# Moving the high/low split of the pick tables from TensorE and PSUM to a VectorE subtract, with new issue points for the high parts

A Trainium2 kernel in raw Bass, reviewed for correctness before it was run.

## The reference

~~~python
import numpy as np
import jax
import jax.numpy as jnp
def _softmax(x, axis=-1):
    return jax.nn.softmax(x, axis=axis)
def _gelu(x):
    return jax.nn.gelu(x, approximate=True)
def _silu(x):
    return jax.nn.silu(x)
def _sigmoid(x):
    return jax.nn.sigmoid(x)
def _layernorm(x, axis=-1, eps=1e-05):
    m = jnp.mean(x, axis=axis, keepdims=True)
    v = jnp.var(x, axis=axis, keepdims=True)
    return (x - m) / jnp.sqrt(v + eps)
def _scatter_add(tgt, idx, src, axis=0):
    return tgt.at[idx].add(src)
def _segment_sum(src, seg, n):
    return jax.ops.segment_sum(src, seg, n)
kernel_name = 'mk_dlrm_tower_d1_rec_r8_85b26d'
def setup_inputs(seed: int=0):
    np.random.seed(seed)
    _w = jnp.asarray
    def _rec_inputs():
        import jax
        import jax.numpy as jnp
        _tk = jax.random.key(seed)
        dense_ctx = jax.random.normal(jax.random.fold_in(_tk, 190), (2048, 16), jnp.float32)
        ids = jnp.stack([jax.random.randint(jax.random.fold_in(_tk, 200 + f), (2048,), 0, v, jnp.int32) for f, v in enumerate([1250, 1250, 12500, 12500, 1000, 1250, 12500, 1000, 1000, 12500, 1250, 1250, 1250, 1000, 1250, 1250, 1000, 1250, 1000, 1250, 1250, 12500, 1250, 12500, 1250, 12500, 1250, 12500, 1250, 1000, 1000, 1000])], axis=1)
        tbl_0 = 0.05 * jax.random.normal(jax.random.fold_in(_tk, 500 + 0), (1250, 256), jnp.float32)
        tbl_1 = 0.05 * jax.random.normal(jax.random.fold_in(_tk, 500 + 1), (1250, 256), jnp.float32)
        tbl_2 = 0.05 * jax.random.normal(jax.random.fold_in(_tk, 500 + 2), (12500, 256), jnp.float32)
        tbl_3 = 0.05 * jax.random.normal(jax.random.fold_in(_tk, 500 + 3), (12500, 256), jnp.float32)
        tbl_4 = 0.05 * jax.random.normal(jax.random.fold_in(_tk, 500 + 4), (1000, 256), jnp.float32)
        tbl_5 = 0.05 * jax.random.normal(jax.random.fold_in(_tk, 500 + 5), (1250, 256), jnp.float32)
        tbl_6 = 0.05 * jax.random.normal(jax.random.fold_in(_tk, 500 + 6), (12500, 256), jnp.float32)
        tbl_7 = 0.05 * jax.random.normal(jax.random.fold_in(_tk, 500 + 7), (1000, 256), jnp.float32)
        tbl_8 = 0.05 * jax.random.normal(jax.random.fold_in(_tk, 500 + 8), (1000, 256), jnp.float32)
        tbl_9 = 0.05 * jax.random.normal(jax.random.fold_in(_tk, 500 + 9), (12500, 256), jnp.float32)
        tbl_10 = 0.05 * jax.random.normal(jax.random.fold_in(_tk, 500 + 10), (1250, 256), jnp.float32)
        tbl_11 = 0.05 * jax.random.normal(jax.random.fold_in(_tk, 500 + 11), (1250, 256), jnp.float32)
        tbl_12 = 0.05 * jax.random.normal(jax.random.fold_in(_tk, 500 + 12), (1250, 256), jnp.float32)
        tbl_13 = 0.05 * jax.random.normal(jax.random.fold_in(_tk, 500 + 13), (1000, 256), jnp.float32)
        tbl_14 = 0.05 * jax.random.normal(jax.random.fold_in(_tk, 500 + 14), (1250, 256), jnp.float32)
        tbl_15 = 0.05 * jax.random.normal(jax.random.fold_in(_tk, 500 + 15), (1250, 256), jnp.float32)
        tbl_16 = 0.05 * jax.random.normal(jax.random.fold_in(_tk, 500 + 16), (1000, 256), jnp.float32)
        tbl_17 = 0.05 * jax.random.normal(jax.random.fold_in(_tk, 500 + 17), (1250, 256), jnp.float32)
        tbl_18 = 0.05 * jax.random.normal(jax.random.fold_in(_tk, 500 + 18), (1000, 256), jnp.float32)
        tbl_19 = 0.05 * jax.random.normal(jax.random.fold_in(_tk, 500 + 19), (1250, 256), jnp.float32)
        tbl_20 = 0.05 * jax.random.normal(jax.random.fold_in(_tk, 500 + 20), (1250, 256), jnp.float32)
        tbl_21 = 0.05 * jax.random.normal(jax.random.fold_in(_tk, 500 + 21), (12500, 256), jnp.float32)
        tbl_22 = 0.05 * jax.random.normal(jax.random.fold_in(_tk, 500 + 22), (1250, 256), jnp.float32)
        tbl_23 = 0.05 * jax.random.normal(jax.random.fold_in(_tk, 500 + 23), (12500, 256), jnp.float32)
        tbl_24 = 0.05 * jax.random.normal(jax.random.fold_in(_tk, 500 + 24), (1250, 256), jnp.float32)
        tbl_25 = 0.05 * jax.random.normal(jax.random.fold_in(_tk, 500 + 25), (12500, 256), jnp.float32)
        tbl_26 = 0.05 * jax.random.normal(jax.random.fold_in(_tk, 500 + 26), (1250, 256), jnp.float32)
        tbl_27 = 0.05 * jax.random.normal(jax.random.fold_in(_tk, 500 + 27), (12500, 256), jnp.float32)
        tbl_28 = 0.05 * jax.random.normal(jax.random.fold_in(_tk, 500 + 28), (1250, 256), jnp.float32)
        tbl_29 = 0.05 * jax.random.normal(jax.random.fold_in(_tk, 500 + 29), (1000, 256), jnp.float32)
        tbl_30 = 0.05 * jax.random.normal(jax.random.fold_in(_tk, 500 + 30), (1000, 256), jnp.float32)
        tbl_31 = 0.05 * jax.random.normal(jax.random.fold_in(_tk, 500 + 31), (1000, 256), jnp.float32)
        _rk = jax.random.fold_in(_tk, 7)
        W_top1 = 0.0441942 * jax.random.normal(jax.random.fold_in(_tk, 801), (512, 512), jnp.float32)
        W_top2 = 0.0441942 * jax.random.normal(jax.random.fold_in(_tk, 802), (512, 256), jnp.float32)
        W_top3 = 0.0625 * jax.random.normal(jax.random.fold_in(_tk, 803), (256, 1), jnp.float32)
        b_top1 = jnp.zeros((512,), jnp.float32)
        b_top2 = jnp.zeros((256,), jnp.float32)
        return (dense_ctx, ids, tbl_0, tbl_1, tbl_2, tbl_3, tbl_4, tbl_5, tbl_6, tbl_7, tbl_8, tbl_9, tbl_10, tbl_11, tbl_12, tbl_13, tbl_14, tbl_15, tbl_16, tbl_17, tbl_18, tbl_19, tbl_20, tbl_21, tbl_22, tbl_23, tbl_24, tbl_25, tbl_26, tbl_27, tbl_28, tbl_29, tbl_30, tbl_31, W_top1, b_top1, W_top2, b_top2, W_top3)
    dense_ctx, ids, tbl_0, tbl_1, tbl_2, tbl_3, tbl_4, tbl_5, tbl_6, tbl_7, tbl_8, tbl_9, tbl_10, tbl_11, tbl_12, tbl_13, tbl_14, tbl_15, tbl_16, tbl_17, tbl_18, tbl_19, tbl_20, tbl_21, tbl_22, tbl_23, tbl_24, tbl_25, tbl_26, tbl_27, tbl_28, tbl_29, tbl_30, tbl_31, W_top1, b_top1, W_top2, b_top2, W_top3 = _rec_inputs()
    def _L0_rec_setup():
        import jax, jax.numpy as jnp
        import numpy as np
        B, N, D = (1024, 32, 256)
        key = jax.random.key(seed)
        x = jax.random.normal(key, (B, N, D), dtype=jnp.float32)
        return {'x': x}
    _L0_rec_all = _L0_rec_setup()
    _L0_rec_in = {k: v for k, v in _L0_rec_all.items() if k in ()}
    del _L0_rec_all
    return {'dense_ctx': dense_ctx, 'ids': ids, 'tbl_0': tbl_0, 'tbl_1': tbl_1, 'tbl_2': tbl_2, 'tbl_3': tbl_3, 'tbl_4': tbl_4, 'tbl_5': tbl_5, 'tbl_6': tbl_6, 'tbl_7': tbl_7, 'tbl_8': tbl_8, 'tbl_9': tbl_9, 'tbl_10': tbl_10, 'tbl_11': tbl_11, 'tbl_12': tbl_12, 'tbl_13': tbl_13, 'tbl_14': tbl_14, 'tbl_15': tbl_15, 'tbl_16': tbl_16, 'tbl_17': tbl_17, 'tbl_18': tbl_18, 'tbl_19': tbl_19, 'tbl_20': tbl_20, 'tbl_21': tbl_21, 'tbl_22': tbl_22, 'tbl_23': tbl_23, 'tbl_24': tbl_24, 'tbl_25': tbl_25, 'tbl_26': tbl_26, 'tbl_27': tbl_27, 'tbl_28': tbl_28, 'tbl_29': tbl_29, 'tbl_30': tbl_30, 'tbl_31': tbl_31, 'W_top1': W_top1, 'b_top1': b_top1, 'W_top2': W_top2, 'b_top2': b_top2, 'W_top3': W_top3}
def reference(dense_ctx, ids, tbl_0, tbl_1, tbl_2, tbl_3, tbl_4, tbl_5, tbl_6, tbl_7, tbl_8, tbl_9, tbl_10, tbl_11, tbl_12, tbl_13, tbl_14, tbl_15, tbl_16, tbl_17, tbl_18, tbl_19, tbl_20, tbl_21, tbl_22, tbl_23, tbl_24, tbl_25, tbl_26, tbl_27, tbl_28, tbl_29, tbl_30, tbl_31, W_top1, b_top1, W_top2, b_top2, W_top3):
    import jax
    import jax.numpy as jnp
    def _L0_rec_ref(x):
        import jax, jax.numpy as jnp
        import numpy as np
        B, N, D = (1024, 32, 256)
        b, n, d = x.shape
        iu, ju = jnp.triu_indices(n, k=1)
        dots = jnp.einsum('bnd,bmd->bnm', x, x)
        return dots[:, iu, ju]
    e = jnp.stack([tbl_0[ids[:, 0]], tbl_1[ids[:, 1]], tbl_2[ids[:, 2]], tbl_3[ids[:, 3]], tbl_4[ids[:, 4]], tbl_5[ids[:, 5]], tbl_6[ids[:, 6]], tbl_7[ids[:, 7]], tbl_8[ids[:, 8]], tbl_9[ids[:, 9]], tbl_10[ids[:, 10]], tbl_11[ids[:, 11]], tbl_12[ids[:, 12]], tbl_13[ids[:, 13]], tbl_14[ids[:, 14]], tbl_15[ids[:, 15]], tbl_16[ids[:, 16]], tbl_17[ids[:, 17]], tbl_18[ids[:, 18]], tbl_19[ids[:, 19]], tbl_20[ids[:, 20]], tbl_21[ids[:, 21]], tbl_22[ids[:, 22]], tbl_23[ids[:, 23]], tbl_24[ids[:, 24]], tbl_25[ids[:, 25]], tbl_26[ids[:, 26]], tbl_27[ids[:, 27]], tbl_28[ids[:, 28]], tbl_29[ids[:, 29]], tbl_30[ids[:, 30]], tbl_31[ids[:, 31]]], axis=1)
    z = _L0_rec_ref(e)
    z = z.reshape(z.shape[0], -1)
    h = jnp.concatenate([z, dense_ctx], axis=1)
    h = jnp.maximum(h @ W_top1 + b_top1, 0.0)
    h = jnp.maximum(h @ W_top2 + b_top2, 0.0)
    y = h @ W_top3
    return y
_drawn_inputs = setup_inputs
def setup_inputs(seed=0):
    import zlib
    import numpy as np
    out = dict(_drawn_inputs(seed))
    spreads = {'b_top1': (0.0, 0.1), 'b_top2': (0.0, 0.1)}
    factors = {}
    for name, (base, spread) in spreads.items():
        noise = np.random.default_rng([zlib.crc32(name.encode()), seed]).standard_normal(out[name].shape)
        drawn = base * np.exp(spread * noise) if base else spread * noise
        out[name] = jnp.asarray(drawn.astype(out[name].dtype))
    for name, factor in factors.items():
        out[name] = (out[name] * factor).astype(out[name].dtype)
    return out
~~~

## The kernel before

This version passed the check below.

~~~python
from contextlib import ExitStack
import concourse.bass as bass
from concourse import mybir
F32 = mybir.dt.float32
F32R = mybir.dt.float32r
I32 = mybir.dt.int32
U32 = mybir.dt.uint32
ALU = mybir.AluOpType
ACT = mybir.ActivationFunctionType
P = 128
N_FIELDS = 32
QUAD = P // N_FIELDS
PICKS = 4
FPU = 4
SPG = P // FPU
BLOCK = 64
GROUP = 256
def dlrm_tower(nc, index_t, base_t, pick_ids, pick_tables, dense_t, table, w1_t, b1_t, w2, b2_t, w3_t, out):
    D = table.shape[1]
    ND = dense_t.shape[1]
    H1, H2 = w2.shape
    HALVES = D // P
    ALL = N_FIELDS // FPU
    UNITS = (N_FIELDS - PICKS) // FPU
    SUBS = BLOCK // SPG
    GATHERS = ALL * SUBS
    BLOCKS = index_t.shape[1] // GATHERS
    FQ, TQ = BLOCK // QUAD, P // QUAD
    TILES = BLOCKS // 2
    BPG = GROUP // BLOCK
    JOBS = PICKS * pick_ids.shape[0]
    M1C, M2C = H1 // P, H2 // P
    KC = N_FIELDS // QUAD
    V = pick_tables[0].shape[0]
    VC = 8
    VP = V // VC
    ROWS, COLS, TURNS = 8, 3, 3
    PIECES = VC * D // 512
    assert HALVES == 2 and ND <= N_FIELDS and VP * VC == V and VP <= P and BPG == PICKS == 4
    def units(t):
        return ALL if t < BPG else UNITS
    def unit(t, u):
        return ALL * min(t, BPG) + UNITS * max(t - BPG, 0) + u
    EARLY = 3 * N_FIELDS // 4
    LATE = N_FIELDS - EARLY
    def last_gathers(v):
        return [((2 * v + k) // UNITS, (2 * v + k) % UNITS) for k in range(SUBS)]
    def gram_parts(t):
        if t >= BLOCKS - 2:
            return {0: (0, FQ // 2), 1: (FQ // 2, FQ)}
        return {2: (0, 4), 3: (4, 8), 4: (8, 12), 5: (12, 16)} if t % 2 == 1 else {1: (0, 6), 2: (6, 11), 3: (11, 16)}
    with ExitStack() as ctx:
        def sb(name, shape, dt=F32):
            return ctx.enter_context(nc.sbuf_tensor(name, shape, dt))
        def pb(name, shape):
            return ctx.enter_context(nc.psum_tensor(name, shape, F32))
        def sem(name):
            return ctx.enter_context(nc.semaphore(name))
        raw = sb("raw", [P, BLOCKS, GATHERS], U32)
        base = sb("base", [P, GATHERS], U32)
        index = sb("index", [P, BLOCKS, GATHERS], U32)
        rows = [sb(f"rows{r}", [P, SUBS, D]) for r in range(ROWS)]
        cols = [sb(f"cols{r}", [P, HALVES, BLOCK, N_FIELDS]) for r in range(COLS)]
        stage = [sb(f"stage{g}", [P, HALVES, GROUP, PICKS]) for g in range(2)]
        pairs = [sb(f"pairs{p}", [P, KC, P]) for p in range(2)]
        hidden1 = sb("hidden1", [P, M1C, P])
        hidden2 = sb("hidden2", [P, M2C, P])
        score = sb("score", [1, 2, P])
        w1_sb = sb("w1_sb", [P, KC, H1])
        w2_sb = sb("w2_sb", [P, M1C, H2])
        w3_sb = sb("w3_sb", [P, M2C])
        b1_sb = sb("b1_sb", [P, M1C])
        b2_sb = sb("b2_sb", [P, M2C])
        identity = sb("identity", [P, P])
        minus_identity = sb("minus_identity", [P, P], F32R)
        row_number = sb("row_number", [VP, VC])
        pick_id = [sb(f"pick_id{k}", [VP, 2, GROUP], I32) for k in range(2)]
        one_hot = [sb(f"one_hot{k}", [VP, VC, GROUP], F32R) for k in range(2)]
        table_raw = [flat[0:VP, :].rearrange("p (c d) -> p c d", c=VC) for flat in
                     [cols[COLS - 1][:, h, :, :].rearrange("p s f -> p (s f)") for h in range(HALVES)] +
                     [stage[1][:, :, :, :].rearrange("p h s j -> p (h s j)")] * 2]
        table_hi = sb("table_hi", [VP, PICKS, VC, D], F32R)
        table_lo = sb("table_lo", [VP, PICKS, VC, D], F32R)
        ps_turn = [pb(f"ps_turn{k}", [P, HALVES, BLOCK, FPU]) for k in range(TURNS)]
        ps_gram = [pb(f"ps_gram{k}", [P, FQ, N_FIELDS]) for k in range(2)]
        ps_l1 = pb("ps_l1", [P, M1C, P])
        ps_pick = pb("ps_pick", [P, HALVES, GROUP])
        ps_wide = pb("ps_wide", [P, 2 * GROUP])
        ps_ids = ps_wide[:, 0:GROUP]
        ps_late = ps_pick[:, :, :].rearrange("p h s -> p (h s)")
        ps_late_l2 = [ps_late[:, P * m:P * (m + 1)] for m in range(M2C)]
        ps_late_l3 = ps_late[0:1, 2 * P:3 * P]
        ps_last_l3 = ps_late[0:1, 3 * P:4 * P]
        ps_flat = [ps_turn[k][:, :, :, :].rearrange("p h s f -> p (h s f)") for k in range(TURNS)]
        ps_early_l1 = [ps_l1[:, 0, 0:QUAD * EARLY], ps_l1[:, 1, 0:QUAD * EARLY],
                       ps_ids[:, 0:QUAD * EARLY], ps_ids[:, P:P + QUAD * EARLY]]
        ps_last_l1 = [ps_flat[m // 2][:, P * (m % 2):P * (m % 2) + QUAD * LATE] for m in range(M1C)]
        ps_last_l2 = [ps_flat[2][:, P * m:P * m + QUAD * LATE] for m in range(M2C)]
        ps_low = [ps_l1[0:VP, :, :].rearrange("p m b -> p (m b)"), ps_pick[0:VP, :, :].rearrange("p h s -> p (h s)")]
        index_loaded = [sem(f"index_loaded{i}") for i in range(2)]
        index_ready = sem("index_ready")
        gathered = [sem(f"gathered{r}") for r in range(ROWS)]
        transposed, cols_ready = sem("transposed"), sem("cols_ready")
        gram_done, pairs_ready = sem("gram_done"), sem("pairs_ready")
        pairs_zeroed = sem("pairs_zeroed")
        dense_loaded = [sem(f"dense_loaded{p}") for p in range(2)]
        identity_zeroed, identity_ready, minus_ready = sem("identity_zeroed"), sem("identity_ready"), sem("minus_ready")
        numbers_ready = sem("numbers_ready")
        w1_loaded, w_loaded = sem("w1_loaded"), sem("w_loaded")
        ids_loaded, ids_spread = [sem(f"ids_loaded{k}") for k in range(2)], sem("ids_spread")
        table_loaded = [sem(f"table_loaded{j}") for j in range(PICKS)]
        hi_ready, low_done, lo_ready = sem("hi_ready"), sem("low_done"), sem("lo_ready")
        one_hot_ready, picked = sem("one_hot_ready"), sem("picked")
        stage_ready, picks_placed = sem("stage_ready"), sem("picks_placed")
        late_pairs_ready = sem("late_pairs_ready")
        half_gram_done, half_pairs_ready = sem("half_gram_done"), sem("half_pairs_ready")
        last_hidden1_ready = sem("last_hidden1_ready")
        l1_done, hidden1_ready = sem("l1_done"), sem("hidden1_ready")
        l2_done, hidden2_ready = sem("l2_done"), sem("hidden2_ready")
        l3_done, score_ready = sem("l3_done"), sem("score_ready")
        stored = [sem(f"stored{p}") for p in range(2)]
        def early(x):
            return x.rearrange("p (j r) -> p j r", j=QUAD)[:, :, 0:EARLY]
        def late(x):
            return x.rearrange("p (j r) -> p j r", j=QUAD)[:, :, EARLY:N_FIELDS]
        def by_quad(x):
            return x.rearrange("p (j r) -> p j r", j=QUAD)
        block = ctx.enter_context(nc.Block())
        @block.sync
        def _(sp):
            sp.dma_start(base[:, :], base_t).then_inc(index_loaded[0], 16)
            index_v = index_t.rearrange("p (t g) -> p t g", t=BLOCKS)
            sp.dma_start(raw[:, 0:1, :], index_v[:, 0:1, :]).then_inc(index_loaded[0], 16)
            sp.dma_start(raw[:, 1:BLOCKS, :], index_v[:, 1:BLOCKS, :]).then_inc(index_loaded[1], 16)
            def load_ids(m):
                g, j = m // 2, 2 * (m % 2)
                sp.dma_start(pick_id[m % 2][:, :, :], pick_ids[g, j:j + 2, :].unsqueeze(0).broadcast_to([VP, 2, GROUP])
                             ).then_inc(ids_loaded[m % 2], 16)
            def load_table(j):
                sp.dma_start(table_raw[j], pick_tables[j].rearrange("(p c) d -> p c d", c=VC)
                             ).then_inc(table_loaded[j], 16)
            def load_dense(n):
                sp.dma_start(pairs[n % 2][0:ND, 0, :], dense_t[n]).then_inc(dense_loaded[n % 2], 16)
            load_ids(0)
            load_ids(1)
            load_table(0)
            load_table(1)
            sp.wait_ge(pairs_zeroed, 2)
            load_dense(0)
            load_dense(1)
            sp.wait_ge(table_loaded[0], 16)
            load_table(2)
            sp.wait_ge(table_loaded[1], 16)
            sp.dma_start(w1_sb[:, :, :], w1_t).then_inc(w1_loaded, 16)
            sp.dma_start(b1_sb[:, :], b1_t).then_inc(w_loaded, 16)
            sp.dma_start(b2_sb[:, :], b2_t).then_inc(w_loaded, 16)
            sp.dma_start(w3_sb[:, :], w3_t).then_inc(w_loaded, 16)
            sp.dma_start(w2_sb[:, :, :], w2.rearrange("(m p) n -> p m n", p=P)).then_inc(w_loaded, 16)
            sp.wait_ge(low_done, 3 * PIECES)
            load_table(3)
            for n in range(TILES):
                if n + 2 < JOBS // 2:
                    sp.wait_ge(ids_spread, 2 * (n + 1))
                    load_ids(n + 2)
                if n + 2 < TILES:
                    sp.wait_ge(l1_done, n + 1)
                    load_dense(n + 2)
                sp.wait_ge(score_ready, n + 1)
                sp.dma_start(out[n:n + 1, :], score[:, n % 2, :]).then_inc(stored[n % 2], 16)
            for p in range(2):
                sp.wait_ge(stored[p], 16 * (TILES // 2))
        @block.gpsimd
        def _(pool):
            pool.memset(identity[:, :], 0.0).then_inc(identity_zeroed, 1)
            pool.iota(row_number[:, :], [[1, VC]], base=0, channel_multiplier=VC,
                      allow_small_or_imprecise_dtypes=True).then_inc(numbers_ready, 1)
            pool.wait_ge(identity_zeroed, 1)
            pool.affine_select(out=identity[:, :], in_=identity[:, :], compare_op=ALU.not_equal, fill=1.0,
                               base=0, pattern=[[-1, P]], channel_multiplier=1).then_inc(identity_ready, 1)
            pool.wait_ge(index_ready, 1)
            for t in range(BLOCKS):
                if t == 1:
                    pool.wait_ge(index_ready, 2)
                for u in range(units(t)):
                    x = unit(t, u)
                    if x >= ROWS:
                        pool.wait_ge(transposed, x - ROWS + 1)
                    for k in range(SUBS):
                        i = SUBS * u + k
                        if t == BLOCKS - 1:
                            s, f = last_gathers(u)[k]
                            i = SUBS * f + s
                        pool.indirect_dma_start(
                            out=rows[x % ROWS][:, k, :], out_offset=None, in_=table,
                            in_offset=bass.IndirectOffsetOnAxis(ap=index[:, t, i:i + 1], axis=0),
                        ).then_inc(gathered[x % ROWS], 16)
        @block.tensor
        def _(pe):
            def transposes(x):
                pe.wait_ge(gathered[x % ROWS], 16 * SUBS * (x // ROWS + 1))
                if x >= TURNS:
                    pe.wait_ge(cols_ready, x - TURNS + 1)
                for h in range(HALVES):
                    for k in range(SUBS):
                        last = pe.transpose(ps_turn[x % TURNS][:, h, SPG * k:SPG * (k + 1), :],
                                            rows[x % ROWS][:, k, h * P:(h + 1) * P], identity[:, :])
                last.then_inc(transposed, 1)
            def split_table(j):
                pe.wait_ge(hi_ready, j + 1)
                if j == 3:
                    pe.wait_ge(hidden1_ready, 1)
                    pe.wait_ge(stage_ready, 2)
                raw_v = table_raw[j].rearrange("p c d -> p (c d)")
                hi_v = table_hi[:, j, :, :].rearrange("p c d -> p (c d)")
                for i in range(PIECES):
                    x = PIECES * j + i
                    if x >= 2:
                        pe.wait_ge(lo_ready, x - 1)
                    pe.matmul(ps_low[x % 2], identity[0:VP, 0:VP], raw_v[:, 512 * i:512 * (i + 1)],
                              start=True, stop=False)
                    pe.matmul(ps_low[x % 2], minus_identity[0:VP, 0:VP], hi_v[:, 512 * i:512 * (i + 1)],
                              start=False, stop=True).then_inc(low_done, 1)
            def pick(q, h):
                j = q % PICKS
                if h == 0:
                    pe.wait_ge(one_hot_ready, q + 1)
                    if q < PICKS:
                        pe.wait_ge(lo_ready, PIECES * (3 if j < 2 else 4))
                    if q >= 1:
                        pe.wait_ge(stage_ready, q)
                for c in range(VC):
                    pe.matmul(ps_pick[:, h, :], table_hi[:, j, c, h * P:(h + 1) * P], one_hot[q % 2][:, c, :],
                              start=(c == 0), stop=False)
                    last = pe.matmul(ps_pick[:, h, :], table_lo[:, j, c, h * P:(h + 1) * P], one_hot[q % 2][:, c, :],
                                     start=False, stop=(c == VC - 1))
                if h == HALVES - 1:
                    last.then_inc(picked, 1)
            def spin(n):
                for _ in range(n):
                    pe.matmul(ps_wide[:, :], identity[:, :], w1_sb[:, 0, :], start=True, stop=True)
            def gram(b, g0, g1):
                if g0 == 0:
                    pe.wait_ge(cols_ready, unit(b + 1, 0))
                    if b >= BPG:
                        pe.wait_ge(picks_placed, b - BPG + 1)
                    if b >= 2:
                        pe.wait_ge(pairs_ready, b - 1)
                for g in range(g0, g1):
                    for h in range(HALVES):
                        for j in range(QUAD):
                            x = cols[b % COLS][:, h, QUAD * g + j, :]
                            last = pe.matmul(ps_gram[b % 2][N_FIELDS * j:N_FIELDS * (j + 1), g, :],
                                             x, x, start=(h == 0), stop=(h == HALVES - 1))
                if g1 == FQ:
                    last.then_inc(gram_done, 1)
            def half_gram(half):
                b = BLOCKS - 1
                pe.wait_ge(cols_ready, unit(b, UNITS // 2) + 1 if half == 0 else unit(BLOCKS, 0))
                if half == 0:
                    pe.wait_ge(picks_placed, b - BPG + 1)
                else:
                    pe.wait_ge(late_pairs_ready, 2)
                pe.wait_ge(pairs_ready, b - 1 + half)
                for g in range(FQ // 2 * half, FQ // 2 * (half + 1)):
                    for h in range(HALVES):
                        for j in range(QUAD):
                            x = cols[b % COLS][:, h, QUAD * g + j, :]
                            last = pe.matmul(ps_gram[(b + half) % 2][N_FIELDS * j:N_FIELDS * (j + 1), g, :],
                                             x, x, start=(h == 0), stop=(h == HALVES - 1))
                last.then_inc(half_gram_done, 1)
            def layer1(n, m0=0, m1=M1C):
                if m0 == 0:
                    pe.wait_ge(pairs_ready, 2 * (n + 1))
                    pe.wait_ge(dense_loaded[n % 2], 16 * (n // 2 + 1))
                    if n == 0:
                        pe.wait_ge(w1_loaded, 16)
                    else:
                        pe.wait_ge(score_ready, n)
                    if n == TILES - 2:
                        pe.wait_ge(late_pairs_ready, 1)
                for m in range(m0, m1):
                    for c in range(KC):
                        last = pe.matmul(ps_l1[:, m, :], w1_sb[:, c, m * P:(m + 1) * P], pairs[n % 2][:, c, :],
                                         start=(c == 0), stop=(c == KC - 1))
                if m1 == M1C:
                    last.then_inc(l1_done, 1)
            def layer2(n):
                pe.wait_ge(hidden1_ready, n + 1)
                if n == 0:
                    pe.wait_ge(w_loaded, 64)
                    pe.wait_ge(lo_ready, PIECES * PICKS)
                if n == TILES - 2:
                    pe.wait_ge(stage_ready, JOBS)
                for m in range(M2C):
                    for c in range(M1C):
                        last = pe.matmul(ps_late_l2[m] if n == TILES - 2 else ps_l1[:, m, :],
                                         w2_sb[:, c, m * P:(m + 1) * P], hidden1[:, c, :],
                                         start=(c == 0), stop=(c == M1C - 1))
                last.then_inc(l2_done, 1)
            def layer3(n):
                pe.wait_ge(hidden2_ready, n + 1)
                for m in range(M2C):
                    last = pe.matmul(ps_late_l3 if n == TILES - 2 else ps_l1[0:1, M2C, :], w3_sb[:, m:m + 1],
                                     hidden2[:, m, :], start=(m == 0), stop=(m == M2C - 1))
                last.then_inc(l3_done, 1)
            def tiled_layer1(out, samples, m0, m1):
                for m in range(m0, m1):
                    for c in range(KC):
                        for j in range(QUAD):
                            p0 = N_FIELDS * j
                            last = pe.matmul(out[m][p0:p0 + N_FIELDS, :],
                                             w1_sb[:, c, m * P + p0:m * P + p0 + N_FIELDS],
                                             samples(pairs[(TILES - 1) % 2][:, c, :]),
                                             start=(c == 0), stop=(c == KC - 1))
                if m1 == M1C:
                    last.then_inc(l1_done, 1)
            def tiled_layer2(out, samples):
                for m in range(M2C):
                    for c in range(M1C):
                        for j in range(QUAD):
                            p0 = N_FIELDS * j
                            last = pe.matmul(out[m][p0:p0 + N_FIELDS, :],
                                             w2_sb[:, c, m * P + p0:m * P + p0 + N_FIELDS],
                                             samples(hidden1[:, c, :]), start=(c == 0), stop=(c == M1C - 1))
                last.then_inc(l2_done, 1)
            def early_layer1(m0, m1):
                if m0 == 0:
                    pe.wait_ge(half_pairs_ready, 2)
                    pe.wait_ge(dense_loaded[(TILES - 1) % 2], 16 * TILES // 2)
                    pe.wait_ge(hidden1_ready, TILES - 1)
                tiled_layer1(ps_early_l1, early, m0, m1)
            def early_layer2():
                pe.wait_ge(hidden1_ready, TILES)
                pe.wait_ge(score_ready, TILES - 1)
                tiled_layer2([p[:, 0:QUAD * EARLY] for p in ps_late_l2], early)
            def last_layer1():
                pe.wait_ge(half_pairs_ready, 4)
                tiled_layer1(ps_last_l1, late, 0, M1C)
            def last_layer2():
                pe.wait_ge(last_hidden1_ready, 2)
                tiled_layer2(ps_last_l2, late)
            def last_layer3():
                pe.wait_ge(hidden2_ready, TILES + 1)
                for m in range(M2C):
                    last = pe.matmul(ps_last_l3, w3_sb[:, m:m + 1], hidden2[:, m, :],
                                     start=(m == 0), stop=(m == M2C - 1))
                last.then_inc(l3_done, 1)
            pe.wait_ge(identity_ready, 1)
            pe.wait_ge(minus_ready, 1)
            for t in range(BLOCKS):
                for u in range(units(t)):
                    transposes(unit(t, u))
                    if t == 1 and u in (4, 5, 6):
                        split_table(u - 4)
                    if t == 3 and u == 6:
                        split_table(3)
                    if 2 <= t and t % 2 == 0 and t - 2 < JOBS and u in (3, 4):
                        pick(t - 2, u - 3)
                    if 2 <= t and t % 2 == 0 and t - 2 < JOBS and u == 6:
                        pick(t - 1, 0)
                    if 3 <= t and t % 2 == 1 and t - 3 < JOBS and u == 0:
                        pick(t - 2, 1)
                    if 3 <= t < BLOCKS - 1 and t % 2 == 1 and u == 1:
                        layer1((t - 3) // 2)
                    if t >= 1 and u in gram_parts(t):
                        gram(t - 1, *gram_parts(t)[u])
                    if t >= 4 and t % 2 == 0 and u == 0:
                        layer2((t - 4) // 2)
                    if t >= 4 and t % 2 == 0 and u == (2 if t == BLOCKS - 2 else 4):
                        layer3((t - 4) // 2)
                    if t == BLOCKS - 2:
                        if u == 2:
                            spin(2)
                        if u == 3:
                            layer1(TILES - 2, 0, M1C // 2)
                        if u == 4:
                            layer1(TILES - 2, M1C // 2, M1C)
                        if u >= 5:
                            spin(1)
                    if t == BLOCKS - 1:
                        if u == 2:
                            layer2(TILES - 2)
                        if u == 3:
                            layer3(TILES - 2)
                            spin(1)
                        if u == 4:
                            half_gram(0)
                        if u == 5:
                            early_layer1(0, M1C // 2)
            half_gram(1)
            early_layer1(M1C // 2, M1C)
            last_layer1()
            early_layer2()
            last_layer2()
            last_layer3()
        @block.scalar
        def _(act):
            def evacuate(t, u):
                x = unit(t, u)
                act.wait_ge(transposed, x + 1)
                if u == 0 and t >= COLS:
                    act.wait_ge(gram_done, t - COLS + 1)
                if t < BLOCKS - 1:
                    act.copy(cols[t % COLS][:, :, :, FPU * u:FPU * (u + 1)], ps_turn[x % TURNS][:, :, :, :]
                             ).then_inc(cols_ready, 1)
                else:
                    for k, (s, f) in enumerate(last_gathers(u)):
                        moved = act.copy(cols[t % COLS][:, :, SPG * s:SPG * (s + 1), FPU * f:FPU * (f + 1)],
                                         ps_turn[x % TURNS][:, :, SPG * k:SPG * (k + 1), :])
                    moved.then_inc(cols_ready, 1)
            def make_hi(j):
                act.wait_ge(table_loaded[j], 16)
                act.copy(table_hi[:, j, :, :], table_raw[j]).then_inc(hi_ready, 1)
            def spread_ids(q):
                m = q // 2
                act.wait_ge(ids_loaded[m % 2], 16 * (m // 2 + 1))
                if q >= 1:
                    act.wait_ge(one_hot_ready, q)
                act.copy(ps_ids[0:VP, :], pick_id[m % 2][:, q % 2, :]).then_inc(ids_spread, 1)
            def take_pick(q):
                act.wait_ge(picked, q + 1)
                act.copy(stage[q // PICKS % 2][:, :, :, q % PICKS], ps_pick[:, :, :]).then_inc(stage_ready, 1)
            def place(b):
                act.wait_ge(stage_ready, PICKS * (b // BPG))
                if b >= COLS:
                    act.wait_ge(gram_done, b - COLS + 1)
                s = BLOCK * (b % BPG)
                act.copy(cols[b % COLS][:, :, :, N_FIELDS - PICKS:N_FIELDS],
                         stage[(b // BPG - 1) % 2][:, :, s:s + BLOCK, :]).then_inc(picks_placed, 1)
            def relu1(n):
                act.wait_ge(l1_done, n + 1)
                if n == 0:
                    act.wait_ge(w_loaded, 64)
                else:
                    act.wait_ge(l2_done, n)
                for m in range(M1C):
                    last = act.activation(hidden1[:, m, :], ps_l1[:, m, :], ACT.Relu, bias=b1_sb[:, m:m + 1])
                last.then_inc(hidden1_ready, 1)
            def regroup_upper(f):
                n, u = f // 2, f % 2
                act.wait_ge(gram_done, f + 1)
                act.wait_ge(l1_done, n - 1)
                for q in range(QUAD):
                    c0 = 1 if q == 0 else 0
                    for j in range(QUAD // 2, QUAD):
                        moved = act.copy(
                            pairs[n % 2][N_FIELDS * q:N_FIELDS * (q + 1), c0:KC, TQ * j + FQ * u:TQ * j + FQ * (u + 1)]
                            .rearrange("p c g -> p g c"),
                            ps_gram[f % 2][N_FIELDS * j:N_FIELDS * (j + 1), :, KC * q + c0:KC * (q + 1)])
                moved.then_inc(late_pairs_ready, 1)
            def regroup_half_upper(half):
                f, g0 = BLOCKS - 1, FQ // 2 * half
                act.wait_ge(half_gram_done, half + 1)
                for q in range(QUAD):
                    c0 = 1 if q == 0 else 0
                    for j in range(QUAD // 2, QUAD):
                        moved = act.copy(
                            pairs[(TILES - 1) % 2][N_FIELDS * q:N_FIELDS * (q + 1), c0:KC,
                                                   TQ * j + FQ + g0:TQ * j + FQ + g0 + FQ // 2]
                            .rearrange("p c g -> p g c"),
                            ps_gram[(f + half) % 2][N_FIELDS * j:N_FIELDS * (j + 1), g0:g0 + FQ // 2,
                                                    KC * q + c0:KC * (q + 1)])
                moved.then_inc(half_pairs_ready, 1)
            act.wait_ge(identity_ready, 1)
            act.mul(minus_identity[:, :], identity[:, :], -1.0).then_inc(minus_ready, 1)
            spread_ids(0)
            for t in range(BLOCKS):
                for u in range(units(t)):
                    if t == 1 and u in (4, 5, 6):
                        make_hi(u - 4)
                    if t == 3 and u == 6:
                        make_hi(3)
                    evacuate(t, u)
                    if t >= 2 and t % 2 == 0 and t - 2 < JOBS and u == 4:
                        take_pick(t - 2)
                    if t >= 3 and t % 2 == 1 and t - 3 < JOBS and u == 0:
                        take_pick(t - 2)
                    if t > BPG and (t - 1) % BPG == 0 and u == 0:
                        place(t - 1)
                    if t > BPG and t % BPG != 0 and u == (2 if t == BLOCKS - 1 else 5):
                        place(t)
                    if t >= 2 and t % 2 == 0 and t < JOBS and u == 3:
                        spread_ids(t)
                    if t % 2 == 1 and t < JOBS and u == 2:
                        spread_ids(t)
                    if 3 <= t < BLOCKS - 1 and t % 2 == 1 and u == 3:
                        relu1((t - 3) // 2)
                    if t == BLOCKS - 2 and u == 1:
                        regroup_upper(BLOCKS - 3)
                    if t == BLOCKS - 2 and u == 6:
                        relu1(TILES - 2)
                    if t == BLOCKS - 1 and u == 1:
                        regroup_upper(BLOCKS - 2)
                    if t == BLOCKS - 1 and u == 4:
                        regroup_half_upper(0)
            regroup_half_upper(1)
            act.wait_ge(l1_done, TILES)
            act.wait_ge(l2_done, TILES - 1)
            for m in range(M1C):
                rectified = act.activation(early(hidden1[:, m, :]), by_quad(ps_early_l1[m]), ACT.Relu,
                                           bias=b1_sb[:, m:m + 1])
            rectified.then_inc(hidden1_ready, 1)
            act.wait_ge(l1_done, TILES + 1)
            for m in range(2):
                rectified = act.activation(late(hidden1[:, m, :]), by_quad(ps_last_l1[m]), ACT.Relu,
                                           bias=b1_sb[:, m:m + 1])
            rectified.then_inc(last_hidden1_ready, 1)
        @block.vector
        def _(dve):
            def make_index(t0, t1):
                n = t1 - t0
                dve.tensor_tensor(index[:, t0:t1, :], raw[:, t0:t1, :],
                                  base[:, :].unsqueeze(1).broadcast_to([P, n, GATHERS]), ALU.add).then_inc(index_ready, 1)
            def make_one_hot(q):
                dve.wait_ge(ids_spread, q + 1)
                if q >= 2:
                    dve.wait_ge(picked, q - 1)
                dve.tensor_tensor(one_hot[q % 2][:, :, :], ps_ids[0:VP, :].unsqueeze(1).broadcast_to([VP, VC, GROUP]),
                                  row_number[:, :].unsqueeze(2).broadcast_to([VP, VC, GROUP]), ALU.is_equal
                                  ).then_inc(one_hot_ready, 1)
            def regroup(f):
                n, u = f // 2, f % 2
                dve.wait_ge(gram_done, f + 1)
                if n >= 2 and u == 0:
                    dve.wait_ge(l1_done, n - 1)
                for q in range(QUAD):
                    c0 = 1 if q == 0 else 0
                    for j in range(QUAD // 2 if f >= BLOCKS - 3 else QUAD):
                        last = dve.tensor_copy(
                            pairs[n % 2][N_FIELDS * q:N_FIELDS * (q + 1), c0:KC, TQ * j + FQ * u:TQ * j + FQ * (u + 1)]
                            .rearrange("p c g -> p g c"),
                            ps_gram[f % 2][N_FIELDS * j:N_FIELDS * (j + 1), :, KC * q + c0:KC * (q + 1)])
                last.then_inc(pairs_ready, 1)
            def relu2(n):
                dve.wait_ge(l2_done, n + 1)
                if n == 0:
                    dve.wait_ge(w_loaded, 64)
                for m in range(M2C):
                    last = dve.tensor_scalar(hidden2[:, m, :], ps_late_l2[m] if n == TILES - 2 else ps_l1[:, m, :], b2_sb[:, m:m + 1],
                                             0.0, ALU.add, ALU.max)
                last.then_inc(hidden2_ready, 1)
            def take_score(n):
                dve.wait_ge(l3_done, n + 1)
                if n >= 2:
                    dve.wait_ge(stored[n % 2], 16 * (n // 2))
                dve.tensor_copy(score[:, n % 2, :], ps_late_l3 if n == TILES - 2 else ps_l1[0:1, M2C, :]
                                ).then_inc(score_ready, 1)
            def regroup_half(half):
                f, g0 = BLOCKS - 1, FQ // 2 * half
                dve.wait_ge(half_gram_done, half + 1)
                for q in range(QUAD):
                    c0 = 1 if q == 0 else 0
                    for j in range(QUAD // 2):
                        last = dve.tensor_copy(
                            pairs[(TILES - 1) % 2][N_FIELDS * q:N_FIELDS * (q + 1), c0:KC,
                                                   TQ * j + FQ + g0:TQ * j + FQ + g0 + FQ // 2]
                            .rearrange("p c g -> p g c"),
                            ps_gram[(f + half) % 2][N_FIELDS * j:N_FIELDS * (j + 1), g0:g0 + FQ // 2,
                                                    KC * q + c0:KC * (q + 1)])
                last.then_inc(half_pairs_ready, 1)
            def relu2_part(part):
                dve.wait_ge(l2_done, TILES + part)
                for m in range(M2C):
                    if part == 0:
                        to, of = early(hidden2[:, m, :]), by_quad(ps_late_l2[m][:, 0:QUAD * EARLY])
                    else:
                        to, of = late(hidden2[:, m, :]), by_quad(ps_last_l2[m])
                    last = dve.tensor_scalar(to, of, b2_sb[:, m:m + 1], 0.0, ALU.add, ALU.max)
                last.then_inc(hidden2_ready, 1)
            for p in range(2):
                dve.memset(pairs[p][0:N_FIELDS, 0, :], 0.0).then_inc(pairs_zeroed, 1)
            dve.wait_ge(index_loaded[0], 32)
            make_index(0, 1)
            dve.wait_ge(index_loaded[1], 16)
            make_index(1, BLOCKS)
            dve.wait_ge(numbers_ready, 1)
            def take_lo(j):
                for i in range(PIECES):
                    x = PIECES * j + i
                    dve.wait_ge(low_done, x + 1)
                    dve.tensor_copy(table_lo[:, j, :, :].rearrange("p c d -> p (c d)")[:, 512 * i:512 * (i + 1)],
                                    ps_low[x % 2]).then_inc(lo_ready, 1)
            make_one_hot(0)
            for t in range(1, BLOCKS):
                if t == 1:
                    take_lo(0)
                    take_lo(1)
                    take_lo(2)
                if t % 2 == 1 and t < JOBS:
                    make_one_hot(t)
                if t == 3:
                    take_lo(3)
                if t % 2 == 0 and 4 <= t < BLOCKS:
                    relu2((t - 4) // 2)
                regroup(t - 1)
                if t % 2 == 0 and 4 <= t < BLOCKS:
                    take_score((t - 4) // 2)
                if t % 2 == 0 and t < JOBS:
                    make_one_hot(t)
            relu2(TILES - 2)
            take_score(TILES - 2)
            regroup_half(0)
            regroup_half(1)
            dve.wait_ge(l1_done, TILES + 1)
            for m in range(2, M1C):
                last = dve.tensor_scalar(late(hidden1[:, m, :]), by_quad(ps_last_l1[m]), b1_sb[:, m:m + 1],
                                         0.0, ALU.add, ALU.max)
            last.then_inc(last_hidden1_ready, 1)
            relu2_part(0)
            relu2_part(1)
            dve.wait_ge(l3_done, TILES)
            dve.wait_ge(stored[(TILES - 1) % 2], 16 * (TILES // 2 - 1))
            dve.tensor_copy(score[:, (TILES - 1) % 2, :], ps_last_l3).then_inc(score_ready, 1)
def kernel(**inputs):
    import numpy as np
    import concourse.bacc as bacc
    from concourse.bass_utils import run_bass_kernel_spmd
    nc = bacc.Bacc("TRN2", target_bir_lowering=False, num_devices=1)
    arrays = {}
    def dram(name, a):
        a = np.ascontiguousarray(a)
        arrays[f"in_{name}"] = a
        return nc.dram_tensor(f"in_{name}", a.shape, mybir.dt.from_np(a.dtype), kind="ExternalInput").ap()
    ids = np.asarray(inputs["ids"])
    n_samples = ids.shape[0]
    tiles, blocks, groups = n_samples // P, n_samples // BLOCK, n_samples // GROUP
    tables = [np.asarray(inputs[f"tbl_{f}"]) for f in range(N_FIELDS)]
    smallest = min(t.shape[0] for t in tables)
    picks = [f for f in range(N_FIELDS) if tables[f].shape[0] == smallest][-PICKS:]
    order = [f for f in range(N_FIELDS) if f not in picks] + picks
    units = N_FIELDS // FPU
    starts = np.cumsum([0] + [tables[f].shape[0] for f in order])[:-1].astype(np.uint32)
    index_t = ids[:, order].reshape(blocks, BLOCK // SPG, SPG, units, FPU).transpose(2, 4, 0, 3, 1)
    index_t = dram("index_t", index_t.reshape(P, -1).astype(np.uint32))
    base_t = dram("base_t", np.repeat(np.tile(starts.reshape(units, FPU).T, (SPG, 1)), BLOCK // SPG, axis=1))
    table = dram("table", np.concatenate([tables[f] for f in order]))
    pick_ids = dram("pick_ids", ids[:, picks].reshape(groups, GROUP, PICKS).transpose(0, 2, 1)[1:].astype(np.int32))
    pick_tables = [dram(f"tbl_{f}", tables[f]) for f in picks]
    dense = np.asarray(inputs["dense_ctx"])
    nd = dense.shape[1]
    dense_t = dram("dense_t", dense.reshape(tiles, P // QUAD, QUAD, nd).transpose(0, 3, 2, 1).reshape(tiles, nd, P))
    w1 = np.asarray(inputs["W_top1"])
    kc = N_FIELDS // QUAD
    w1_t = np.zeros((QUAD, N_FIELDS, kc, w1.shape[1]), w1.dtype)
    for i in range(N_FIELDS):
        for k in range(i + 1, N_FIELDS):
            a, b = min(order[i], order[k]), max(order[i], order[k])
            w1_t[k // kc, i, k % kc] = w1[a * (2 * N_FIELDS - 1 - a) // 2 + b - a - 1]
    w1_t[0, 0:nd, 0] = w1[N_FIELDS * (N_FIELDS - 1) // 2:]
    w1_t = dram("w1_t", w1_t.reshape(P, kc, -1))
    w2 = dram("W_top2", inputs["W_top2"])
    b1_t, b2_t, w3_t = (dram(n, np.asarray(inputs[n]).reshape(-1, P).T) for n in ("b_top1", "b_top2", "W_top3"))
    out = nc.dram_tensor("scores", (tiles, P), F32, kind="ExternalOutput").ap()
    dlrm_tower(nc, index_t, base_t, pick_ids, pick_tables, dense_t, table, w1_t, b1_t, w2, b2_t, w3_t, out)
    result = run_bass_kernel_spmd(nc, [arrays], core_ids=[0])
    scores = np.asarray(result.results[0]["scores"])
    return scores.reshape(tiles, QUAD, P // QUAD).transpose(0, 2, 1).reshape(n_samples, 1)
~~~

## The change

The one-hot lookup needs each pick table as a float32r high part plus a float32r remainder. The earlier version formed the remainder on TensorE as identity times raw minus identity times high, in eight 512-column PSUM pieces per pair of tables, and VectorE copied each piece out. The new version has VectorE subtract the high part from the raw table in SBUF, one instruction per table. This removes `minus_identity`, the `ps_low` banks, the `low_done` semaphore and 32 matmuls from TensorE, and lets ScalarE make the high parts earlier.

~~~diff
--- before.py
+++ after.py
@@ -34,9 +34,8 @@
     V = pick_tables[0].shape[0]
     VC = 8
     VP = V // VC
     ROWS, COLS, TURNS = 8, 3, 3
-    PIECES = VC * D // 512
     assert HALVES == 2 and ND <= N_FIELDS and VP * VC == V and VP <= P and BPG == PICKS == 4
     def units(t):
         return ALL if t < BPG else UNITS
     def unit(t, u):
@@ -71,9 +70,8 @@
         w3_sb = sb("w3_sb", [P, M2C])
         b1_sb = sb("b1_sb", [P, M1C])
         b2_sb = sb("b2_sb", [P, M2C])
         identity = sb("identity", [P, P])
-        minus_identity = sb("minus_identity", [P, P], F32R)
         row_number = sb("row_number", [VP, VC])
         pick_id = [sb(f"pick_id{k}", [VP, 2, GROUP], I32) for k in range(2)]
         one_hot = [sb(f"one_hot{k}", [VP, VC, GROUP], F32R) for k in range(2)]
         table_raw = [flat[0:VP, :].rearrange("p (c d) -> p c d", c=VC) for flat in
@@ -95,22 +93,21 @@
         ps_early_l1 = [ps_l1[:, 0, 0:QUAD * EARLY], ps_l1[:, 1, 0:QUAD * EARLY],
                        ps_ids[:, 0:QUAD * EARLY], ps_ids[:, P:P + QUAD * EARLY]]
         ps_last_l1 = [ps_flat[m // 2][:, P * (m % 2):P * (m % 2) + QUAD * LATE] for m in range(M1C)]
         ps_last_l2 = [ps_flat[2][:, P * m:P * m + QUAD * LATE] for m in range(M2C)]
-        ps_low = [ps_l1[0:VP, :, :].rearrange("p m b -> p (m b)"), ps_pick[0:VP, :, :].rearrange("p h s -> p (h s)")]
         index_loaded = [sem(f"index_loaded{i}") for i in range(2)]
         index_ready = sem("index_ready")
         gathered = [sem(f"gathered{r}") for r in range(ROWS)]
         transposed, cols_ready = sem("transposed"), sem("cols_ready")
         gram_done, pairs_ready = sem("gram_done"), sem("pairs_ready")
         pairs_zeroed = sem("pairs_zeroed")
         dense_loaded = [sem(f"dense_loaded{p}") for p in range(2)]
-        identity_zeroed, identity_ready, minus_ready = sem("identity_zeroed"), sem("identity_ready"), sem("minus_ready")
+        identity_zeroed, identity_ready = sem("identity_zeroed"), sem("identity_ready")
         numbers_ready = sem("numbers_ready")
         w1_loaded, w_loaded = sem("w1_loaded"), sem("w_loaded")
         ids_loaded, ids_spread = [sem(f"ids_loaded{k}") for k in range(2)], sem("ids_spread")
         table_loaded = [sem(f"table_loaded{j}") for j in range(PICKS)]
-        hi_ready, low_done, lo_ready = sem("hi_ready"), sem("low_done"), sem("lo_ready")
+        hi_ready, lo_ready = sem("hi_ready"), sem("lo_ready")
         one_hot_ready, picked = sem("one_hot_ready"), sem("picked")
         stage_ready, picks_placed = sem("stage_ready"), sem("picks_placed")
         late_pairs_ready = sem("late_pairs_ready")
         half_gram_done, half_pairs_ready = sem("half_gram_done"), sem("half_pairs_ready")
@@ -155,9 +152,9 @@
             sp.dma_start(b1_sb[:, :], b1_t).then_inc(w_loaded, 16)
             sp.dma_start(b2_sb[:, :], b2_t).then_inc(w_loaded, 16)
             sp.dma_start(w3_sb[:, :], w3_t).then_inc(w_loaded, 16)
             sp.dma_start(w2_sb[:, :, :], w2.rearrange("(m p) n -> p m n", p=P)).then_inc(w_loaded, 16)
-            sp.wait_ge(low_done, 3 * PIECES)
+            sp.wait_ge(lo_ready, 3)
             load_table(3)
             for n in range(TILES):
                 if n + 2 < JOBS // 2:
                     sp.wait_ge(ids_spread, 2 * (n + 1))
@@ -204,29 +201,14 @@
                     for k in range(SUBS):
                         last = pe.transpose(ps_turn[x % TURNS][:, h, SPG * k:SPG * (k + 1), :],
                                             rows[x % ROWS][:, k, h * P:(h + 1) * P], identity[:, :])
                 last.then_inc(transposed, 1)
-            def split_table(j):
-                pe.wait_ge(hi_ready, j + 1)
-                if j == 3:
-                    pe.wait_ge(hidden1_ready, 1)
-                    pe.wait_ge(stage_ready, 2)
-                raw_v = table_raw[j].rearrange("p c d -> p (c d)")
-                hi_v = table_hi[:, j, :, :].rearrange("p c d -> p (c d)")
-                for i in range(PIECES):
-                    x = PIECES * j + i
-                    if x >= 2:
-                        pe.wait_ge(lo_ready, x - 1)
-                    pe.matmul(ps_low[x % 2], identity[0:VP, 0:VP], raw_v[:, 512 * i:512 * (i + 1)],
-                              start=True, stop=False)
-                    pe.matmul(ps_low[x % 2], minus_identity[0:VP, 0:VP], hi_v[:, 512 * i:512 * (i + 1)],
-                              start=False, stop=True).then_inc(low_done, 1)
             def pick(q, h):
                 j = q % PICKS
                 if h == 0:
                     pe.wait_ge(one_hot_ready, q + 1)
                     if q < PICKS:
-                        pe.wait_ge(lo_ready, PIECES * (3 if j < 2 else 4))
+                        pe.wait_ge(lo_ready, j + 1)
                     if q >= 1:
                         pe.wait_ge(stage_ready, q)
                 for c in range(VC):
                     pe.matmul(ps_pick[:, h, :], table_hi[:, j, c, h * P:(h + 1) * P], one_hot[q % 2][:, c, :],
@@ -287,9 +269,8 @@
             def layer2(n):
                 pe.wait_ge(hidden1_ready, n + 1)
                 if n == 0:
                     pe.wait_ge(w_loaded, 64)
-                    pe.wait_ge(lo_ready, PIECES * PICKS)
                 if n == TILES - 2:
                     pe.wait_ge(stage_ready, JOBS)
                 for m in range(M2C):
                     for c in range(M1C):
@@ -345,16 +326,11 @@
                     last = pe.matmul(ps_last_l3, w3_sb[:, m:m + 1], hidden2[:, m, :],
                                      start=(m == 0), stop=(m == M2C - 1))
                 last.then_inc(l3_done, 1)
             pe.wait_ge(identity_ready, 1)
-            pe.wait_ge(minus_ready, 1)
             for t in range(BLOCKS):
                 for u in range(units(t)):
                     transposes(unit(t, u))
-                    if t == 1 and u in (4, 5, 6):
-                        split_table(u - 4)
-                    if t == 3 and u == 6:
-                        split_table(3)
                     if 2 <= t and t % 2 == 0 and t - 2 < JOBS and u in (3, 4):
                         pick(t - 2, u - 3)
                     if 2 <= t and t % 2 == 0 and t - 2 < JOBS and u == 6:
                         pick(t - 1, 0)
@@ -460,16 +436,14 @@
                             .rearrange("p c g -> p g c"),
                             ps_gram[(f + half) % 2][N_FIELDS * j:N_FIELDS * (j + 1), g0:g0 + FQ // 2,
                                                     KC * q + c0:KC * (q + 1)])
                 moved.then_inc(half_pairs_ready, 1)
-            act.wait_ge(identity_ready, 1)
-            act.mul(minus_identity[:, :], identity[:, :], -1.0).then_inc(minus_ready, 1)
             spread_ids(0)
             for t in range(BLOCKS):
                 for u in range(units(t)):
-                    if t == 1 and u in (4, 5, 6):
-                        make_hi(u - 4)
-                    if t == 3 and u == 6:
+                    if t == 1 and u in (1, 3, 5):
+                        make_hi(u // 2)
+                    if t == 2 and u == 2:
                         make_hi(3)
                     evacuate(t, u)
                     if t >= 2 and t % 2 == 0 and t - 2 < JOBS and u == 4:
                         take_pick(t - 2)
@@ -573,24 +547,21 @@
             make_index(0, 1)
             dve.wait_ge(index_loaded[1], 16)
             make_index(1, BLOCKS)
             dve.wait_ge(numbers_ready, 1)
-            def take_lo(j):
-                for i in range(PIECES):
-                    x = PIECES * j + i
-                    dve.wait_ge(low_done, x + 1)
-                    dve.tensor_copy(table_lo[:, j, :, :].rearrange("p c d -> p (c d)")[:, 512 * i:512 * (i + 1)],
-                                    ps_low[x % 2]).then_inc(lo_ready, 1)
+            def make_lo(j):
+                dve.wait_ge(hi_ready, j + 1)
+                dve.tensor_tensor(table_lo[:, j, :, :], table_raw[j], table_hi[:, j, :, :].bitcast(F32),
+                                  ALU.subtract).then_inc(lo_ready, 1)
             make_one_hot(0)
             for t in range(1, BLOCKS):
                 if t == 1:
-                    take_lo(0)
-                    take_lo(1)
-                    take_lo(2)
+                    for j in range(PICKS - 1):
+                        make_lo(j)
                 if t % 2 == 1 and t < JOBS:
                     make_one_hot(t)
                 if t == 3:
-                    take_lo(3)
+                    make_lo(3)
                 if t % 2 == 0 and 4 <= t < BLOCKS:
                     relu2((t - 4) // 2)
                 regroup(t - 1)
                 if t % 2 == 0 and 4 <= t < BLOCKS:
~~~

## The check

The check is the build for the chip, then a run in the instruction-level simulator with its race detector on. The run must end, and the outputs must be finite and agree with the reference within bounds. The ways it can end:

A. it passes
B. a data race: two accesses to the same memory (SBUF, PSUM or DRAM) that nothing orders, a PSUM bank conflict among them
C. a semaphore race: a wait that different increments can meet, or an increment or clear that is not ordered with a wait and can change what the wait sees
D. deadlock or hang: instructions wait on each other for ever, whether the build finds the cycle, the simulator stops, or the run times out
E. NaN or inf turns up in an output or on the way
F. wrong values: finite, but they differ from the reference by more than the check allows
G. a read of memory that was never written or still holds another tile's data, or an access out of bounds
H. the build refuses the kernel: no space, an operand or instruction that the hardware rules do not allow, or a check of the builder such as low-precision accumulation
I. the chip stops the program with an error

## The review, before the run

**Raw tables 0 and 1, held in `cols[2]`.** This place deserves the least trust. `table_raw[0]` and `table_raw[1]` are the two halves of `cols[COLS - 1]`, partitions 0 to 124. SP loads them. ScalarE reads them in `make_hi`, and now VectorE reads them in `make_lo(0)` and `make_lo(1)`. The next writer is ScalarE's `evacuate(2, 0)`, which copies into `cols[2][:, :, :, 0:4]` on all 128 partitions and both halves, so it overlaps both raw tables.

In the old code TensorE was the last reader. Its `split_table(0..2)` stood before `transposes(16)` in its stream, so `act.wait_ge(transposed, x + 1)` covered the reads. That cover is gone, so each path from `make_lo` to `evacuate(2, 0)` needs checking:
- The `gram_done` wait in `evacuate` needs `t >= COLS`; at t = 2 it is skipped.
- `transposed >= 17` comes from PE, which by then has waited on `identity_ready`, `gathered`, `cols_ready` and, in `gram(0)`, `cols_ready` again. `pairs_ready` is first waited on at `gram(2)`, and `lo_ready` first at `pick(0, 0)` (t = 2, u = 3).
- The gathers wait on `index_ready` and `transposed`. VectorE raises `index_ready` before any `make_lo`.
- ScalarE's `spread_ids(1)` waits on `one_hot_ready >= 1`, raised by `make_one_hot(0)`, also before `make_lo(0)`.
- `make_hi(3)` waits on `table_loaded[3]`, and SP issues that load after `sp.wait_ge(lo_ready, 3)`. This does order ScalarE behind `make_lo(0..2)`, but only from `if t == 2 and u == 2`.

So `evacuate(2, 0)` and `evacuate(2, 1)` run with no edge from VectorE's reads of the same bytes. `hi_ready` points only from ScalarE to VectorE.

By time the reads probably finish first. `make_lo(1)` takes about 2.3 µs at the rate in the Trainium skill, "VectorE: DVE Perf Modes", while ScalarE still has `make_hi(2)` and five evacuations before `evacuate(2, 0)`. That is only luck of timing; a detector that follows semaphore order has nothing to accept.

**`stage[1]`, raw tables 2 and 3.** Safe. `load_table(3)` follows `lo_ready >= 3`, which implies that `make_hi(2)` and `make_lo(2)` are done. `take_pick(4)` is the next writer. It waits for `picked >= 5`, and PE reaches `pick(4)` only after `pick(3)` waited for `lo_ready >= 4`.

**`table_hi`, `table_lo`.** Safe. `pick` waits for `lo_ready >= j + 1`, and `make_lo(j)` waited for `hi_ready >= j + 1`. Both semaphores rise in order, on one engine each, to 4.

**PSUM.** `ps_low` aliased `ps_l1` and `ps_pick`. With it gone, `layer1(0)` and `pick(0)` are the first users of those banks, so dropping the `lo_ready` wait in `layer2` and the two waits at j = 3 is right.

**Deadlock.** ScalarE stops at t = 2, u = 2 for `table_loaded[3]`. That needs SP, then `lo_ready` 3, then `hi_ready` 3 from t = 1, u = 5. `make_one_hot(0)` needs only `spread_ids(0)` and the iota. At t = 3 VectorE takes `make_one_hot(3)`, which needs `picked` 2 and `ids_spread` 4, and then `make_lo(3)`, with `hi_ready` 4 long raised. `pick(3, 0)` comes at t = 4, u = 6. No cycle.

**Build rules.** Both inputs of the subtract start at partition 0, so the different-quadrant hazard on that same skill page does not arise. Shapes are [125, 8, 256] throughout. The float32r output is written by the subtract itself, and the bitcast keeps the 4-byte width.

**Numerics.** raw minus high, rounded to float32r, is the same remainder as before. No unwritten memory is read.

Chances: A 0.09, B 0.83, C 0.01, D 0.02, E 0.01, F 0.01, G 0.01, H 0.02, I 0.00.

Forecast: B

## The result

The version failed with a data race.

~~~text
RaceCondition: Single-core race (core 0)
WRITE(cols2) without proper synchronization with prior op READ(cols2) which is DVE instruction #6, but this WRITE is only synchronized with DVE instructions through #5.
Prior Instruction I-10185 : DVE TensorTensor wait:S[hi_ready]>=1 out=[dt.float32r@table_lo_set:[[8192, 125], [1, 2048]]] in=[dt.float32@cols2_set:[[4096, 125], [1, 2048]], dt.float32@table_hi_set:[[8192, 125], [1, 2048]]] op=AluOpType.subtract  update:S[lo_ready]++1
Current Instruction I-9357 : ACT TensorCopy wait:S[transposed]>=17 out=[dt.float32@cols2_set:[[4096, 128], [32, 128], [1, 4]]] in=[dt.float32@ps_turn1_set:[[512, 128], [1, 512]]]  update:S[cols_ready]++1
~~~

## The repair

A later version passed the same check. Against the failing version:

~~~diff
--- before.py
+++ after.py
@@ -376,6 +376,8 @@
                 act.wait_ge(transposed, x + 1)
                 if u == 0 and t >= COLS:
                     act.wait_ge(gram_done, t - COLS + 1)
+                if u == 0 and t == COLS - 1:
+                    act.wait_ge(lo_ready, 2)
                 if t < BLOCKS - 1:
                     act.copy(cols[t % COLS][:, :, :, FPU * u:FPU * (u + 1)], ps_turn[x % TURNS][:, :, :, :]
                              ).then_inc(cols_ready, 1)
@@ -395,6 +397,8 @@
                 act.copy(ps_ids[0:VP, :], pick_id[m % 2][:, q % 2, :]).then_inc(ids_spread, 1)
             def take_pick(q):
                 act.wait_ge(picked, q + 1)
+                if q == PICKS:
+                    act.wait_ge(lo_ready, PICKS)
                 act.copy(stage[q // PICKS % 2][:, :, :, q % PICKS], ps_pick[:, :, :]).then_inc(stage_ready, 1)
             def place(b):
                 act.wait_ge(stage_ready, PICKS * (b // BPG))
~~~

## Which parts matter

Each of these was run through the same check:

- only the part of the repair at lines 379 to 379 (from `if t < BLOCKS - 1:`) of the failing version: passed the check
- only the part of the repair at lines 398 to 398 (from `act.copy(stage[q // PICKS % 2][:, :, :, q % PICKS], ps_pick[:, :, :]).`) of the failing version: failed with a data race, as before

## Why

**Shared memory.** `table_raw[0]` and `table_raw[1]` are views of the two halves of `cols[COLS - 1]`, that is `cols[2]`, on partitions 0 to 124. The change makes VectorE the last reader of both views, in `make_lo(0)` and `make_lo(1)`. The next writer of those bytes is ScalarE, in `evacuate(2, 0)`.

**The two instructions in the message.** The writer waits on `transposed` for 17. `unit(2, 0)` is 8 * 2 + 0 = 16 and `evacuate` waits for `x + 1`, so this is `evacuate(2, 0)`. Its source `ps_turn1` agrees, since 16 % 3 = 1.

The reader is DVE instruction #6. VectorE's stream is two memsets (#1, #2), `make_index` twice (#3, #4), `make_one_hot(0)` (#5) and then `make_lo(0)` (#6). Its wait, `hi_ready` for 1, agrees.

**Why order reaches #5 and stops.** At t = 1, u = 2 ScalarE runs `spread_ids(1)`, whose `act.wait_ge(one_hot_ready, q)` waits for 1. `make_one_hot(0)` raises that, so ScalarE knows of VectorE's work through #5.

Nothing before `evacuate(2, 0)` carries a later VectorE increment to ScalarE:
- `hi_ready` runs from ScalarE to VectorE.
- The `gram_done` wait in `evacuate` is skipped, because t = 2 is less than `COLS`.
- PE's chain behind `transposed` has not yet met `pairs_ready` (first at `layer1(0)`, t = 3, u = 1) or `lo_ready` (first at `pick(0, 0)`, t = 2, u = 3).
- `make_hi(3)` waits for a load that SP issues after `sp.wait_ge(lo_ready, 3)`. That would give the order, but it comes at t = 2, u = 2, which is two evacuations too late.

**What the change removed.** Before it, the last reader of the raw tables was TensorE. `split_table(0)` to `split_table(2)` stood in PE's stream at t = 1, ahead of `transposes(16)`. So `act.wait_ge(transposed, x + 1)` also covered those reads, although it was written for `ps_turn`. Moving the read to VectorE removed that cover and put nothing in its place.

**The repair.** The part at line 379 adds `act.wait_ge(lo_ready, 2)` for `u == 0 and t == COLS - 1`. Only `make_lo` raises `lo_ready`, one per table in VectorE's order, so 2 means that both subtracts over `cols[2]` have completed. One wait is enough, because the later ScalarE writes to `cols[2]` follow it in the same stream.

The wait adds no cycle. It needs `hi_ready` 2, which ScalarE raised at t = 1, u = 3, and VectorE runs `make_lo(0)` and `make_lo(1)` before its first `regroup`. This is a cure: the write now follows the read's completion.

This part alone passed the check. The part at line 398, `act.wait_ge(lo_ready, PICKS)` in `take_pick(4)`, failed as before when run alone. It guards `stage[1]`, which holds raw tables 2 and 3, and it is not needed. `take_pick(4)` already waits for `picked` 5, and PE reaches `pick(4)` only after `pick(3, 0)` has waited for `lo_ready` 4.

**What is not settled.** The message names only `make_lo(0)`. That `make_lo(1)` is exposed in the same way follows from the code; no separate report of it was shown. A wait for `lo_ready` 1 only was not run. Nor does the message say whether the read and the write overlapped in time; it reports missing order.

## On a chip

It could do harm: the Trainium skill, "Trainium Architecture — The Big Picture", says that the engines run in parallel and synchronise only through semaphores, so a late subtract could read gathered embeddings in place of raw table values and leave finite but wrong remainders in `table_lo`. At the instruction rates in the skill's "VectorE: DVE Perf Modes" the reads would probably finish first, and nothing shown measures this on a chip.

## The review in hindsight

The forecast was right, and so was the place. The deciding step was to ask who now reads `table_raw` last and who writes those bytes next, and then to notice that "That cover is gone". The review followed the waits ahead of `evacuate(2, 0)` and found that `one_hot_ready` reaches only `make_one_hot(0)`, which is the tool's "through #5". It also saw that `make_hi(3)` gives the order too late, at u = 2. One detail was off without changing the outcome: PE first waits on `pairs_ready` in `layer1(0)` at t = 3, u = 1, just before `gram(2)`, which is still after `transposes(16)`.

Its clearing of `stage[1]` through `pick(3)` and `lo_ready >= 4` was borne out as well: the repair passed without the extra wait in `take_pick`.

## What to carry to other kernels

When a read moves from one engine to another, look for every later writer of the same bytes and ask which wait used to cover the old reader. Here a wait on TensorE's `transposed`, written for a PSUM buffer, had also protected an SBUF overlay because of TensorE's program order. Scratch views laid over a working buffer need their own check: follow the semaphores from the new reader's completion to the first later write of the underlying buffer by each engine or DMA queue. An edge that arrives two instructions after that write does not protect it, even if timing makes a clash unlikely.
